# A change to a kernel

A Trainium2 kernel in raw Bass. Each change is traced through the code before it is run; then its result is given, and at the end why.

## The inputs

The reference program's inputs, by name, type and shape:

~~~text
x: float32 [4, 512, 512]
ctx_1024: float32 [4, 512, 256]
g_xattn: float32 [1]
g_ffn: float32 [1]
L0_xattn_in_proj_w: float32 [512, 256]
L0_xattn_conv_w: float32 [512, 4]
L0_xattn_conv_b: float32 [512]
L0_xattn_x_proj_w: float32 [48, 512]
L0_xattn_dt_proj_w: float32 [512, 16]
L0_xattn_dt_proj_b: float32 [512]
L0_xattn_A_log: float32 [512, 16]
L0_xattn_D: float32 [512]
L0_ffn_gate_w: float32 [8, 512]
L0_ffn_wd: float32 [8, 128, 512]
L0_ffn_bd: float32 [8, 128]
L0_ffn_wu: float32 [8, 512, 128]
L0_ffn_bu: float32 [8, 512]
L0_ffn_ws_d: float32 [128, 512]
L0_ffn_bs_d: float32 [128]
L0_ffn_ws_u: float32 [512, 128]
L0_ffn_bs_u: float32 [512]
~~~

## The kernel

This version passes the check below.

~~~python
from contextlib import ExitStack
import concourse.bass as bass
from concourse import mybir
ALU = mybir.AluOpType
ACT = mybir.ActivationFunctionType
F32 = mybir.dt.float32
BF16 = mybir.dt.bfloat16
U32 = mybir.dt.uint32
P = 128
NB = 4
L = 512
DM = 512
DCTX = 256
KC = DCTX // P
NW = DM // P
NS = 16
PAIR = 2
NG = NS // PAIR
GB = NW * NG
R = 16
TAPS = 4
NX = 8
NE = NX + 1
NT = L // P
RING = 4
LAG = 2
LOW = 64
EPS = 1e-5
DMA = 16
PARTS = 3
NC = PARTS * NX
POOL_CONSTS = 8 + PARTS + NX
ROUTE_STEPS = 19
PREP_JOBS = {
    (0, 1): [("in_proj", 0)], (1, 1): [("in_proj", 1)], (2, 1): [("in_proj", 2)], (2, 3): [("in_proj", 3)],
    (3, 0): [("x_proj", 0)],
}
CONVS = {(0, 3): 0, (1, 3): 1, (2, 3): 2, (2, 5): 3}
SILUS = {(0, 4): 0, (1, 4): 1, (2, 4): 2, (2, 7): 3}
DT_GROUP = 3
FFN_JOBS = {
    (0, 4): [("mean", 0)], (0, 7): [("var", 0)],
    (1, 2): [("logits", 0), ("down", 0)], (1, 4): [("down", 1)], (1, 5): [("comb", 0), ("down", 2)],
    (1, 6): [("down", 3)], (1, 7): [("down", 4)],
    (2, 0): [("down", 5)], (2, 1): [("down", 6)], (2, 2): [("down", 7)], (2, 4): [("down", 8)],
    (2, 5): [("mix", 0), ("mix", 1)], (2, 6): [("mix", 2)], (2, 7): [("mix", 3), ("mix", 4)],
    (3, 0): [("mix", 5), ("mix", 6)], (3, 1): [("mix", 7), ("up", 0)],
    (3, 3): [("up", 1)], (3, 5): [("up", 2)], (3, 6): [("up", 3)],
}
GELUS = [((2, 4), 0, 5), ((2, 7), 5, NE)]
SQUARE_SLOT = (0, 6)
def jobs_of_slot(b, c, g):
    jobs = []
    if g == DT_GROUP and (b_scan(b) or c == NW - 1) and not is_int(b, NB) and not (is_int(b, NB - 1) and c == NW - 1):
        jobs.append(("dt", c))
    if b_prep(b):
        jobs += PREP_JOBS.get((c, g), [])
    if b_ffn(b):
        jobs += FFN_JOBS.get((c, g), [])
    return jobs
def outs_of_slot(b, c, g, later=1):
    k = NG * c + g - later
    return jobs_of_slot(b, k // NG, k % NG) if k >= 0 else []
def is_int(b, value):
    return isinstance(b, int) and b == value
def b_prep(b):
    return not (isinstance(b, int) and b >= NB - 1)
def b_ffn(b):
    return not (isinstance(b, int) and b <= 0)
def b_scan(b):
    return not (isinstance(b, int) and (b < 0 or b == NB))
def jobs_of_body(b):
    return [j for c in range(NW) for g in range(NG) for j in jobs_of_slot(b, c, g)]
BEFORE_FIRST = len(jobs_of_body(-1))
BEFORE_FULL = BEFORE_FIRST + len(jobs_of_body(0))
PER_FULL = len(jobs_of_body(1))
assert PER_FULL % 2 == 0
ORDER = {b: jobs_of_body(b) for b in range(-1, NB + 1)}
BEFORE = {-1: 0, 0: BEFORE_FIRST, NB: BEFORE_FULL + (NB - 2) * PER_FULL + len(ORDER[NB - 1])}
BEFORE.update({b: BEFORE_FULL + (b - 1) * PER_FULL for b in range(1, NB)})
def work(b, name, k=0):
    if isinstance(b, int):
        j = BEFORE[b] + ORDER[b].index((name, k))
        return j % 2, j // 2 + 1
    j = BEFORE_FULL - PER_FULL + ORDER[1].index((name, k))
    return j % 2, b * (PER_FULL // 2) + (j // 2 + 1)
def mamba_moe_kernel(nc, x, xT, ctxT, g_xattn, g_ffn, in_wT, conv_w, conv_b, xp_wT, dt_wT, dt_b, A_log, D,
                     gate_wT, wdT, bdT, wuT, bu, ws_dT, bs_d, ws_uT, bs_u, out):
    bc_dram = nc.dram_tensor("bc_scratch", (NB, 2 * NS, L), F32, kind="Internal").ap()
    x2_dram = nc.dram_tensor("x2_scratch", (NB, DM, L), F32, kind="Internal").ap()
    with ExitStack() as ctx:
        def sb(name, shape, dt=F32):
            return ctx.enter_context(nc.sbuf_tensor(name, shape, dt))
        def sem(name):
            return ctx.enter_context(nc.semaphore(name))
        decay = ctx.enter_context(nc.psum_tensor("decay", [P, 2, PAIR, L], F32))
        du = ctx.enter_context(nc.psum_tensor("du", [P, L], F32))
        y = ctx.enter_context(nc.psum_tensor("y", [P, L], F32))
        wk = ctx.enter_context(nc.psum_tensor("wk", [P, 2, L], F32))
        in_w = sb("in_w", [P, KC, DM])
        xp_w = sb("xp_w", [P, NW, R + 2 * NS])
        rows_w = sb("rows_w", [LOW + NC + 1, DM])
        dt_w, b_up = rows_w[0:R, :], rows_w[LOW:LOW + NC + 1, :]
        gate_w = sb("gate_w", [P, NW, NX])
        w_down = sb("w_down", [P, NW, NE, P])
        w_up = sb("w_up", [P, NE, DM])
        conv_taps = sb("conv_taps", [P, NW, TAPS])
        conv_bias = sb("conv_bias", [P, NW])
        dt_bias = sb("dt_bias", [P, NW])
        d_skip = sb("d_skip", [P, NW])
        b_down = sb("b_down", [P, NE])
        a_neg = sb("a_neg", [P, NW, NS])
        gates = sb("gates", [P, 2])
        ident = sb("ident", [P, P])
        mean_w = sb("mean_w", [P, P])
        sel = sb("sel", [NC, NX], BF16)
        expert_no = sb("expert_no", [P, NX])
        consts = sb("consts", [P, 3])
        eps, minus_half, minus_one = (consts[:, k:k + 1] for k in range(3))
        ctx_in = sb("ctx_in", [P, KC, L])
        xpad = sb("xpad", [P, TAPS - 1 + L])
        u = sb("u", [P, NW + 1, L])
        rows_in = sb("rows_in", [LOW + NC + 1, L])
        x_dbl, combT = rows_in[0:R + 2 * NS, :], rows_in[LOW:LOW + NC + 1, :]
        comb_parts = sb("comb_parts", [NC, L], BF16)
        sp_e = sb("sp_e", [P, L])
        sp_w = sb("sp_w", [P, L])
        sp_l = sb("sp_l", [P, L])
        delta = sb("delta", [P, 2, L])
        bc = sb("bc", [P, NG, 2, PAIR, L])
        z = sb("z", [P, 2, L])
        z_stat = sb("z_stat", [P, 6])
        z_mv = sb("z_mv", [P, 2])
        z_ln = sb("z_ln", [P, 4])
        ring = sb("ring", [P, RING, PAIR, L])
        x_res = sb("x_res", [P, L])
        x2 = sb("x2", [P, NW, L])
        xn = sb("xn", [P, NW, L])
        h = sb("h", [P, NE, L])
        logit = sb("logit", [P, NT, NX])
        top = sb("top", [P, NT, NX])
        top_no = sb("top_no", [P, NT, NX], U32)
        top_f = sb("top_f", [P, NT, 2])
        share = sb("share", [P, 4, NT, 1])
        pick = sb("pick", [P, 3, NT, NX])
        part16 = sb("part16", [P, NT, NX], BF16)
        parts = sb("parts", [P, NT, PARTS, NX])
        x_out = sb("x_out", [P, 2, L])
        ssm_loaded = sem("ssm_loaded")
        ffn_loaded = sem("ffn_loaded")
        pool_consts = sem("pool_consts")
        dve_consts = sem("dve_consts")
        act_consts = sem("act_consts")
        ctx_loaded = sem("ctx_loaded")
        z_loaded = [sem(f"z_loaded{k}") for k in range(2)]
        res_loaded = sem("res_loaded")
        u_copied = sem("u_copied")
        xdbl_stored = sem("xdbl_stored")
        b_loaded = [sem(f"b_loaded{k}") for k in range(NG)]
        c_loaded = [sem(f"c_loaded{k}") for k in range(NG)]
        x2_stored = sem("x2_stored")
        x2_loaded = [sem(f"x2_loaded{k}") for k in range(2)]
        out_stored = [sem(f"out_stored{k}") for k in range(2)]
        filled = [sem(f"filled{k}") for k in range(2)]
        drained = [sem(f"drained{k}") for k in range(2)]
        u_ready = sem("u_ready")
        softplus = sem("softplus")
        sp_fix = sem("sp_fix")
        sp_sum = sem("sp_sum")
        delta_ready = sem("delta_ready")
        du_ready = sem("du_ready")
        exp_ready = sem("exp_ready")
        outer_ready = sem("outer_ready")
        scanned = sem("scanned")
        weighted = sem("weighted")
        skipped = sem("skipped")
        paired = sem("paired")
        summed = sem("summed")
        conv_step = sem("conv_step")
        z_stats = sem("z_stats")
        z_scale = sem("z_scale")
        siluz_ready = sem("siluz_ready")
        gated = sem("gated")
        x2_ready = sem("x2_ready")
        squared = sem("squared")
        rstd_step = sem("rstd_step")
        route_step = sem("route_step")
        route_exp = sem("route_exp")
        gelu_done = sem("gelu_done")
        passed = sem("passed")
        block = ctx.enter_context(nc.Block())
        N_SSM = 9
        N_FFN = 9 + PARTS
        def wait(eng, s, value):
            if not isinstance(value, int) or value > 0:
                eng.wait_ge(s, value)
        def wait_filled(eng, b, name, k=0):
            bank, n = work(b, name, k)
            eng.wait_ge(filled[bank], n)
            return bank
        def wait_drained(eng, b, name, k=0):
            bank, n = work(b, name, k)
            eng.wait_ge(drained[bank], n)
        def apart(eng):
            eng.sem_inc(passed, 1)
        def u_place(c):
            return NW if c == NW - 1 else c
        def u_there(eng, b, c):
            if c == NW - 1:
                eng.wait_ge(u_copied, DMA * (b + 1))
            else:
                eng.wait_ge(u_ready, NW * b + c + 1)
        def each_batch(eng, body):
            body(-1)
            body(0)
            with eng.Fori(1, NB - 1) as b:
                body(b)
            body(NB - 1)
            body(NB)
        @block.sync
        def _(sp):
            def load_ctx(m):
                sp.dma_start(ctx_in[:], ctxT[m].rearrange("(k p) l -> p k l", p=P)).then_inc(ctx_loaded, DMA)
            def load_z(bb, c):
                wait(sp, gated, NW * bb + c - 1)
                apart(sp)
                sp.dma_start(z[:, c % 2, :], x[bb, c * P:(c + 1) * P, :]).then_inc(z_loaded[c % 2], DMA)
            def load_bc(m, g):
                wait(sp, outer_ready, GB * (m - 1) + GB - NG + g + 1)
                wait(sp, weighted, GB * (m - 1) + GB - NG + g + 1)
                apart(sp)
                for k, s in ((0, b_loaded[g]), (1, c_loaded[g])):
                    rows = bc_dram[m, k * NS + PAIR * g:k * NS + PAIR * g + PAIR, :].rearrange("n l -> (n l)")
                    sp.dma_start(bc[:, g, k].rearrange("p n l -> p (n l)"),
                                 rows.rearrange("(o f) -> o f", o=1).broadcast_to([P, PAIR * L])).then_inc(s, DMA)
            def reload_x2(m, d):
                wait(sp, x2_stored, DMA * (m + 1))
                wait(sp, out_stored[d % 2], DMA * (2 * m + d // 2))
                apart(sp)
                sp.dma_start(x_out[:, d % 2, :], x2_dram[m, d * P:(d + 1) * P, :]).then_inc(x2_loaded[d % 2], DMA)
            def store_out(b, m, d):
                wait_drained(sp, b, "up", d)
                apart(sp)
                sp.dma_start(out[m, d * P:(d + 1) * P, :], x_out[:, d % 2, :]).then_inc(out_stored[d % 2], DMA)
            load_ctx(0)
            sp.dma_start(in_w[:], in_wT.rearrange("(k p) e -> p k e", p=P)).then_inc(ssm_loaded, DMA)
            sp.dma_start(conv_taps[:], conv_w).then_inc(ssm_loaded, DMA)
            sp.dma_start(conv_bias[:], conv_b).then_inc(ssm_loaded, DMA)
            sp.dma_start(xp_w[:], xp_wT.rearrange("(c p) k -> p c k", p=P)).then_inc(ssm_loaded, DMA)
            sp.dma_start(dt_w, dt_wT).then_inc(ssm_loaded, DMA)
            sp.dma_start(dt_bias[:], dt_b).then_inc(ssm_loaded, DMA)
            sp.dma_start(a_neg[:], A_log).then_inc(ssm_loaded, DMA)
            sp.dma_start(d_skip[:], D).then_inc(ssm_loaded, DMA)
            sp.dma_start(gates[:, 0:1], g_xattn.rearrange("(o f) -> o f", o=1).broadcast_to([P, 1])).then_inc(ssm_loaded, DMA)
            load_z(0, 0)
            def load_ffn_weights():
                sp.dma_start(gates[:, 1:2], g_ffn.rearrange("(o f) -> o f", o=1).broadcast_to([P, 1])).then_inc(ffn_loaded, DMA)
                sp.dma_start(gate_w[:], gate_wT.rearrange("(k p) x -> p k x", p=P)).then_inc(ffn_loaded, DMA)
                sp.dma_start(w_down[:, :, 0:NX, :], wdT.rearrange("(k p) x j -> p k x j", p=P)).then_inc(ffn_loaded, DMA)
                sp.dma_start(w_down[:, :, NX, :], ws_dT.rearrange("(k p) j -> p k j", p=P)).then_inc(ffn_loaded, DMA)
                sp.dma_start(w_up[:, 0:NX, :], wuT).then_inc(ffn_loaded, DMA)
                sp.dma_start(w_up[:, NX, :], ws_uT).then_inc(ffn_loaded, DMA)
                sp.dma_start(b_down[:, 0:NX], bdT).then_inc(ffn_loaded, DMA)
                sp.dma_start(b_down[:, NX:NE], bs_d.rearrange("(p o) -> p o", o=1)).then_inc(ffn_loaded, DMA)
                for k in range(PARTS):
                    sp.dma_start(b_up[k * NX:(k + 1) * NX, :], bu).then_inc(ffn_loaded, DMA)
                sp.dma_start(b_up[NC:NC + 1, :], bs_u.rearrange("(o d) -> o d", o=1)).then_inc(ffn_loaded, DMA)
            def copy_u(b):
                wait(sp, gated, NW * b)
                sp.wait_ge(u_ready, NW * (b + 1))
                apart(sp)
                sp.dma_start(u[:, NW, :], u[:, NW - 1, :]).then_inc(u_copied, DMA)
            def body(b):
                m = b - 1
                if b_prep(b) and not is_int(b, -1):
                    sp.wait_ge(u_ready, NW * (b + 1))
                    apart(sp)
                    load_ctx(b + 1)
                for c in range(NW):
                    if b_scan(b) and c == 1:
                        copy_u(b)
                    if b_ffn(b) and c == 3:
                        reload_x2(m, 2)
                        store_out(b, m, 1)
                        reload_x2(m, 3)
                    if b_scan(b):
                        if not (is_int(b, NB - 1) and c == NW - 1):
                            load_z(b + (c + 1) // NW, (c + 1) % NW) if c < NW - 1 else load_z(b + 1, 0)
                        wait(sp, x2_ready, NW * b + c)
                        apart(sp)
                        sp.dma_start(x_res[:], xT[b, c * P:(c + 1) * P, :]).then_inc(res_loaded, DMA)
                    if b_ffn(b) and c == 0:
                        wait(sp, x2_ready, NW * (m + 1))
                        apart(sp)
                        sp.dma_start(x2_dram[m].rearrange("(k p) l -> p k l", p=P), x2[:]).then_inc(x2_stored, DMA)
                    if b_ffn(b) and c == 1:
                        reload_x2(m, 0)
                        reload_x2(m, 1)
                    if b_ffn(b) and c == 2:
                        store_out(b, m, 0)
                    if b_prep(b) and c == 3:
                        wait_drained(sp, b, "x_proj")
                        apart(sp)
                        sp.dma_start(bc_dram[b + 1], x_dbl[R:R + 2 * NS, :]).then_inc(xdbl_stored, DMA)
                        sp.wait_ge(xdbl_stored, DMA * (b + 2))
                        for g in range(NG):
                            load_bc(b + 1, g)
                            if b_ffn(b) and g == 3:
                                store_out(b, m, 2)
                            if b_ffn(b) and g == 6:
                                store_out(b, m, 3)
                    elif b_ffn(b) and c == 3:
                        store_out(b, m, 2)
                        store_out(b, m, 3)
                if is_int(b, -1):
                    load_ffn_weights()
            each_batch(sp, body)
            for k in range(2):
                sp.wait_ge(out_stored[k], DMA * 2 * NB)
        @block.gpsimd
        def _(pool):
            made = [0]
            def link(ins):
                made[0] += 1
                ins.then_inc(pool_consts, 1)
                pool.wait_ge(pool_consts, made[0])
            link(nc.gpsimd.memset(ident[:], 0.0))
            link(nc.gpsimd.affine_select(out=ident[:], in_=ident[:], compare_op=ALU.not_equal, fill=1.0, base=0,
                                         pattern=[[-1, P]], channel_multiplier=1))
            link(nc.gpsimd.memset(mean_w[:], 1.0 / DM))
            link(nc.gpsimd.memset(combT, 1.0))
            link(nc.gpsimd.memset(sel[:], 0.0))
            for k in range(PARTS):
                link(nc.gpsimd.affine_select(out=sel[:], in_=sel[:], compare_op=ALU.not_equal, fill=1.0, base=-k * NX,
                                             pattern=[[-1, NX]], channel_multiplier=1))
            for k, value in enumerate((EPS, -0.5, -1.0)):
                link(nc.gpsimd.memset(consts[:, k:k + 1], value))
            for k in range(NX):
                link(nc.gpsimd.memset(expert_no[:, k:k + 1], float(k)))
            assert made[0] == POOL_CONSTS
            def softplus_sum(w, par):
                pool.wait_ge(softplus, 3 * w + 3)
                pool.wait_ge(sp_fix, 2 * w + 2)
                nc.gpsimd.tensor_tensor(sp_l[:], sp_l[:], sp_w[:], ALU.add).then_inc(sp_sum, 1)
                pool.wait_ge(sp_sum, w + 1)
                nc.gpsimd.tensor_tensor(delta[:, par, :], delta[:, par, :], sp_l[:], ALU.add).then_inc(delta_ready, 1)
            def z_affine(w):
                pool.wait_ge(z_stats, 2 * w + 2)
                wait(pool, siluz_ready, w)
                nc.gpsimd.tensor_tensor(z_ln[:, 0:1], z_mv[:, 1:2], eps, ALU.add)
                nc.gpsimd.tensor_tensor(z_ln[:, 1:2], z_mv[:, 0:1], minus_one, ALU.mult).then_inc(z_scale, 1)
                pool.wait_ge(z_scale, 3 * w + 1)
                nc.gpsimd.tensor_tensor(z_ln[:, 2:3], z_ln[:, 0:1], minus_half, ALU.pow).then_inc(z_scale, 1)
                pool.wait_ge(z_scale, 3 * w + 2)
                nc.gpsimd.tensor_tensor(z_ln[:, 3:4], z_ln[:, 1:2], z_ln[:, 2:3], ALU.mult).then_inc(z_scale, 1)
            def residual(w, c):
                pool.wait_ge(gated, w + 1)
                pool.wait_ge(res_loaded, DMA * (w + 1))
                nc.gpsimd.tensor_tensor(x2[:, c, :], x2[:, c, :], x_res[:], ALU.add).then_inc(x2_ready, 1)
            def body(b):
                for c in range(NW):
                    w = NW * b + c
                    for g in range(NG):
                        if b_scan(b):
                            i = GB * b + NG * c + g
                            slot = (NG * c + g) % RING
                            if g == 1:
                                z_affine(w)
                            pool.wait_ge(scanned, i + 1)
                            if c == 0:
                                pool.wait_ge(c_loaded[g], DMA * (b + 1))
                            nc.gpsimd.tensor_tensor(ring[:, slot], ring[:, slot], bc[:, g, 1], ALU.mult).then_inc(weighted, 1)
                        if g == 3 and (b_scan(b) and not is_int(b, 0) or is_int(b, 0) and c > 0 or is_int(b, NB) and c == 0):
                            residual(w - 1, (c - 1) % NW)
                        if ("dt", c) in outs_of_slot(b, c, g, 2):
                            softplus_sum(w + 1, (c + 1) % 2)
            each_batch(pool, body)
        @block.scalar
        def _(act):
            act.wait_ge(ssm_loaded, DMA * N_SSM)
            nc.scalar.activation(a_neg[:], a_neg[:], ACT.Exp).then_inc(act_consts, 1)
            nc.scalar.activation(gates[:, 0:1], gates[:, 0:1], ACT.Tanh).then_inc(act_consts, 1)
            act.wait_ge(pool_consts, POOL_CONSTS)
            act.wait_ge(dve_consts, 2)
            def exps(b, c, g):
                w, i = NW * b + c, GB * b + NG * c + g
                if g == 0:
                    act.wait_ge(delta_ready, w + 1)
                wait(act, scanned, i - 1)
                for n in range(PAIR):
                    last = nc.scalar.activation(decay[:, g % 2, n, 1:L], delta[:, c % 2, 1:L], ACT.Exp,
                                                scale=a_neg[:, c, PAIR * g + n:PAIR * g + n + 1])
                last.then_inc(exp_ready, 1)
            def in_proj_out(b, c):
                bank = wait_filled(act, b, "in_proj", c)
                wait(act, conv_step, (TAPS - 1) * (NW * (b + 1) + c))
                nc.scalar.activation(xpad[:, TAPS - 1:], wk[:, bank, :], ACT.Copy)
                if not is_int(b, -1):
                    if c == NW - 1:
                        act.wait_ge(u_copied, DMA * (b + 1))
                    else:
                        act.wait_ge(skipped, NW * b + c + 1)
                nc.scalar.activation(u[:, c, :], wk[:, bank, :], ACT.Identity, scale=conv_taps[:, c, TAPS - 1:TAPS],
                                     bias=conv_bias[:, c:c + 1]).then_inc(drained[bank], 1)
            def silu_u(b, c):
                act.wait_ge(conv_step, (TAPS - 1) * (NW * (b + 1) + c + 1))
                nc.scalar.activation(u[:, c, :], u[:, c, :], ACT.Silu).then_inc(u_ready, 1)
            def silu_z(b, c):
                w = NW * b + c
                act.wait_ge(z_scale, 3 * w + 3)
                nc.scalar.activation(z[:, c % 2, :], z[:, c % 2, :], ACT.Silu, scale=z_ln[:, 2:3],
                                     bias=z_ln[:, 3:4]).then_inc(siluz_ready, 1)
            def dt_softplus(b, c):
                w, cn = NW * b + c + 1, (c + 1) % NW
                bank = wait_filled(act, b, "dt", c)
                wait(act, sp_fix, 2 * w)
                wait(act, softplus, 3 * w)
                nc.scalar.activation(sp_e[:], wk[:, bank, :], ACT.Abs, bias=dt_bias[:, cn:cn + 1]).then_inc(softplus, 1)
                wait(act, du_ready, w - 1)
                wait(act, exp_ready, NG * (w - 1))
                nc.scalar.activation(delta[:, cn % 2, :], wk[:, bank, :], ACT.Relu, bias=dt_bias[:, cn:cn + 1]).then_inc(drained[bank], 1)
                act.wait_ge(softplus, 3 * w + 1)
                nc.scalar.activation(sp_e[:], sp_e[:], ACT.Exp, scale=-1.0).then_inc(softplus, 1)
                act.wait_ge(softplus, 3 * w + 2)
                wait(act, delta_ready, w)
                nc.scalar.activation(sp_l[:], sp_e[:], ACT.Ln, bias=1.0).then_inc(softplus, 1)
            def jobs_out(b, c, g):
                m = b - 1
                for name, k in outs_of_slot(b, c, g):
                    if name == "in_proj":
                        in_proj_out(b, k)
                    if name == "x_proj":
                        bank = wait_filled(act, b, name)
                        wait(act, xdbl_stored, DMA * (b + 1))
                        nc.scalar.activation(x_dbl, wk[0:R + 2 * NS, bank, :], ACT.Copy).then_inc(drained[bank], 1)
                    if name == "dt":
                        dt_softplus(b, k)
                    if name == "var":
                        bank = wait_filled(act, b, name)
                        nc.scalar.activation(wk[:, bank, :], wk[:, bank, :], ACT.Ln, bias=eps).then_inc(rstd_step, 1)
                        act.wait_ge(rstd_step, 2 * m + 1)
                        nc.scalar.activation(wk[:, bank, :], wk[:, bank, :], ACT.Exp, scale=-0.5).then_inc(rstd_step, 1)
                    if name == "logits":
                        act.wait_ge(route_step, ROUTE_STEPS * m + 4)
                        nc.scalar.activation(share[:, 1], share[:, 0], ACT.Exp).then_inc(route_exp, 1)
                    if name == "comb":
                        bank = wait_filled(act, b, name)
                        nc.scalar.activation(combT[0:NC, :], wk[0:NC, bank, :], ACT.Copy)
                        nc.scalar.activation(comb_parts[:], wk[0:NC, bank, :], ACT.Copy).then_inc(drained[bank], 1)
                    if name == "down":
                        bank = wait_filled(act, b, name, k)
                        nc.scalar.activation(h[:, k, :], wk[:, bank, :], ACT.Identity, bias=b_down[:, k:k + 1]).then_inc(drained[bank], 1)
                if b_ffn(b) and (c, g) == SQUARE_SLOT:
                    wait_drained(act, b, "mean")
                    wait(act, out_stored[(NW - 1) % 2], DMA * 2 * m)
                    nc.scalar.activation(h[:, 0:NW, :], xn[:], ACT.Square).then_inc(squared, 1)
            def gelus(b, c, g):
                for slot, first, end in GELUS:
                    if b_ffn(b) and slot == (c, g):
                        for j in range(end - 2, end):
                            wait_drained(act, b, "down", j)
                        nc.scalar.activation(h[:, first:end, :], h[:, first:end, :], ACT.Gelu).then_inc(gelu_done, 1)
            def body(b):
                if is_int(b, 0):
                    act.wait_ge(ffn_loaded, DMA * N_FFN)
                    nc.scalar.activation(gates[:, 1:2], gates[:, 1:2], ACT.Tanh).then_inc(act_consts, 1)
                for c in range(NW):
                    for g in range(NG):
                        if b_scan(b):
                            if g < NG - 1:
                                exps(b, c, g + 1)
                            elif c < NW - 1:
                                exps(b, c + 1, 0)
                            elif not is_int(b, NB - 1):
                                exps(b + 1, 0, 0)
                        jobs_out(b, c, g)
                        if b_scan(b) and g == 4:
                            silu_z(b, c)
                        if b_prep(b) and (c, g) in SILUS:
                            silu_u(b, SILUS[c, g])
                        gelus(b, c, g)
                if is_int(b, -1):
                    exps(0, 0, 0)
            each_batch(act, body)
        @block.vector
        def _(dve):
            nc.vector.memset(xpad[:, 0:TAPS - 1], 0.0)
            nc.vector.memset(decay[:, :, :, 0:1], 0.0).then_inc(dve_consts, 1)
            dve.wait_ge(act_consts, 1)
            nc.vector.tensor_scalar(a_neg[:], a_neg[:], -1.0, None, ALU.mult).then_inc(dve_consts, 1)
            def delta_u(b, c):
                w = NW * b + c
                dve.wait_ge(delta_ready, w + 1)
                u_there(dve, b, c)
                wait(dve, outer_ready, NG * w)
                nc.vector.tensor_tensor(du[:], delta[:, c % 2, :], u[:, u_place(c), :], ALU.mult).then_inc(du_ready, 1)
                dve.wait_ge(du_ready, w + 1)
            def group(b, c, g):
                i = GB * b + NG * c + g
                slot = (NG * c + g) % RING
                if c == 0:
                    dve.wait_ge(b_loaded[g], DMA * (b + 1))
                if g % 2 == 0:
                    wait(dve, summed, (GB // 2) * b + (NG * c + g - RING) // 2 + 1)
                else:
                    wait(dve, paired, (GB // 2) * b + (NG * c + g - 1 - RING) // 2 + 1)
                nc.vector.tensor_tensor(ring[:, slot], du[:, None, :].broadcast_to([P, PAIR, L]), bc[:, g, 0],
                                        ALU.mult).then_inc(outer_ready, 1)
                dve.wait_ge(outer_ready, i + 1)
                dve.wait_ge(exp_ready, i + 1)
                states = ring[:, slot].rearrange("p n l -> p (n l)")
                nc.vector.tensor_tensor_scan(states, decay[:, g % 2].rearrange("p n l -> p (n l)"), states, 0.0,
                                             ALU.mult, ALU.add).then_inc(scanned, 1)
            def skip(b, c):
                w, slot = NW * b + c, NG * c % RING
                dve.wait_ge(weighted, NG * w + 1)
                nc.vector.scalar_tensor_tensor(ring[:, slot, 0, :], u[:, u_place(c), :], d_skip[:, c:c + 1],
                                               ring[:, slot, 0, :], ALU.mult, ALU.add).then_inc(skipped, 1)
            def add_pair(b, k):
                slot = k % RING
                dve.wait_ge(weighted, GB * b + k + 2)
                if k % NG == 0:
                    dve.wait_ge(skipped, NW * b + k // NG + 1)
                nc.vector.tensor_tensor(ring[:, slot], ring[:, slot], ring[:, slot + 1], ALU.add).then_inc(paired, 1)
            def conv(b, c):
                wait_drained(dve, b, "in_proj", c)
                for k in range(TAPS - 1):
                    nc.vector.scalar_tensor_tensor(u[:, c, :], xpad[:, k:k + L], conv_taps[:, c, k:k + 1], u[:, c, :],
                                                   ALU.mult, ALU.add).then_inc(conv_step, 1)
                    if k < TAPS - 2:
                        dve.wait_ge(conv_step, (TAPS - 1) * (NW * (b + 1) + c) + k + 1)
            def stats_z(b, c):
                w = NW * b + c
                dve.wait_ge(z_loaded[c % 2], DMA * (2 * b + c // 2 + 1))
                wait(dve, z_scale, 3 * w)
                nc.vector.bn_stats(z_stat[:], z[:, c % 2, :]).then_inc(z_stats, 1)
                dve.wait_ge(z_stats, 2 * w + 1)
                apart(dve)
                nc.vector.bn_aggr(z_mv[:], z_stat[:]).then_inc(z_stats, 1)
            def gate(b, c):
                w = NW * b + c
                dve.wait_ge(summed, NG // 2 * (w + 1))
                dve.wait_ge(siluz_ready, w + 1)
                if not is_int(b, 0):
                    dve.wait_ge(x2_stored, DMA * b)
                nc.vector.scalar_tensor_tensor(x2[:, c, :], y[:], gates[:, 0:1], z[:, c % 2, :], ALU.mult,
                                               ALU.mult).then_inc(gated, 1)
            def softplus_fix(b, c):
                w = NW * b + c + 1
                dve.wait_ge(softplus, 3 * w + 2)
                wait(dve, delta_ready, w)
                nc.vector.tensor_scalar(sp_w[:], sp_e[:], 1.0, -1.0, ALU.add, ALU.add).then_inc(sp_fix, 1)
                dve.wait_ge(sp_fix, 2 * w + 1)
                nc.vector.scalar_tensor_tensor(sp_w[:], sp_w[:], -1.0, sp_e[:], ALU.mult, ALU.add).then_inc(sp_fix, 1)
            def centre(b):
                bank = wait_filled(dve, b, "mean")
                nc.vector.tensor_tensor(xn[:], x2[:], wk[:, bank, None, :].broadcast_to([P, NW, L]),
                                        ALU.subtract).then_inc(drained[bank], 1)
                wait_drained(dve, b, "mean")
            def normalise(b):
                m = b - 1
                bank, _ = work(b, "var")
                dve.wait_ge(rstd_step, 2 * m + 2)
                dve.wait_ge(squared, m + 1)
                nc.vector.tensor_tensor(xn[:], xn[:], wk[:, bank, None, :].broadcast_to([P, NW, L]),
                                        ALU.mult).then_inc(drained[bank], 1)
            def route(b):
                m = b - 1
                steps = [0]
                def link(ins):
                    steps[0] += 1
                    ins.then_inc(route_step, 1)
                    dve.wait_ge(route_step, ROUTE_STEPS * m + steps[0])
                def over_experts(t):
                    return t.broadcast_to([P, NT, NX])
                bank = wait_filled(dve, b, "logits")
                nc.vector.tensor_copy(logit[:].rearrange("p t x -> p (t x)"), wk[:, bank, 0:NT * NX]).then_inc(drained[bank], 1)
                wait_drained(dve, b, "logits")
                apart(dve)
                for t in range(NT):
                    last = nc.vector.max(top[:, t, :], logit[:, t, :])
                link(last)
                apart(dve)
                for t in range(NT):
                    last = nc.vector.max_index(top_no[:, t, :], top[:, t, :], logit[:, t, :])
                link(last)
                link(nc.vector.tensor_copy(top_f[:], top_no[:, :, 0:2]))
                link(nc.vector.tensor_tensor(share[:, 0], top[:, :, 1:2], top[:, :, 0:1], ALU.subtract))
                numbers = expert_no[:, None, :].broadcast_to([P, NT, NX])
                link(nc.vector.tensor_tensor(pick[:, 0], numbers, over_experts(top_f[:, :, 0:1]), ALU.is_equal))
                link(nc.vector.tensor_tensor(pick[:, 1], numbers, over_experts(top_f[:, :, 1:2]), ALU.is_equal))
                dve.wait_ge(route_exp, m + 1)
                link(nc.vector.tensor_scalar(share[:, 2], share[:, 1], 1.0, None, ALU.add))
                link(nc.vector.reciprocal(share[:, 2], share[:, 2]))
                link(nc.vector.tensor_tensor(share[:, 3], share[:, 1], share[:, 2], ALU.mult))
                link(nc.vector.tensor_tensor(pick[:, 0], pick[:, 0], over_experts(share[:, 2]), ALU.mult))
                link(nc.vector.tensor_tensor(pick[:, 1], pick[:, 1], over_experts(share[:, 3]), ALU.mult))
                link(nc.vector.tensor_tensor(pick[:, 2], pick[:, 0], pick[:, 1], ALU.add))
                link(nc.vector.tensor_copy(part16[:], pick[:, 2]))
                link(nc.vector.tensor_copy(parts[:, :, 0, :], part16[:]))
                link(nc.vector.tensor_tensor(pick[:, 2], pick[:, 2], parts[:, :, 0, :], ALU.subtract))
                link(nc.vector.tensor_copy(part16[:], pick[:, 2]))
                link(nc.vector.tensor_copy(parts[:, :, 1, :], part16[:]))
                link(nc.vector.tensor_tensor(parts[:, :, 2, :], pick[:, 2], parts[:, :, 1, :], ALU.subtract))
                link(nc.vector.tensor_copy(top_f[:, :, 0:1], share[:, 0]))
                assert steps[0] == ROUTE_STEPS
            def mix(b, k):
                m = b - 1
                bank = wait_filled(dve, b, "mix", k)
                dve.wait_ge(gelu_done, len(GELUS) * m + (1 if k < GELUS[0][2] else 2))
                nc.vector.tensor_tensor(h[:, k, :], h[:, k, :], wk[:, bank, :], ALU.mult).then_inc(drained[bank], 1)
            def up_out(b, d):
                m = b - 1
                bank = wait_filled(dve, b, "up", d)
                dve.wait_ge(x2_loaded[d % 2], DMA * (2 * m + d // 2 + 1))
                nc.vector.scalar_tensor_tensor(x_out[:, d % 2, :], wk[:, bank, :], gates[:, 1:2], x_out[:, d % 2, :],
                                               ALU.mult, ALU.add).then_inc(drained[bank], 1)
            def body(b):
                for c in range(NW):
                    for g in range(NG):
                        if g == 2 and (b_scan(b) and not is_int(b, 0) or is_int(b, 0) and c > 0 or is_int(b, NB) and c == 0):
                            if c == 0:
                                gate(b - 1, NW - 1)
                            else:
                                gate(b, c - 1)
                        if b_scan(b):
                            if g == 0:
                                delta_u(b, c)
                            group(b, c, g)
                            if g == 0:
                                stats_z(b, c)
                            if g == 1:
                                skip(b, c)
                        if g % 2 == 0:
                            k = NG * c + g - LAG
                            if k >= 0 and b_scan(b):
                                add_pair(b, k)
                            elif k < 0 and b_ffn(b):
                                add_pair(b - 1, GB + k)
                        if b_prep(b) and (c, g) in CONVS:
                            conv(b, CONVS[c, g])
                        if ("dt", c) in outs_of_slot(b, c, g, 2):
                            softplus_fix(b, c)
                        for name, k in outs_of_slot(b, c, g):
                            if name == "mean":
                                centre(b)
                            if name == "var":
                                normalise(b)
                            if name == "logits":
                                route(b)
                            if name == "mix":
                                mix(b, k)
                            if name == "up":
                                up_out(b, k)
                if is_int(b, 0):
                    dve.wait_ge(act_consts, 3)
            dve.wait_ge(act_consts, 2)
            each_batch(dve, body)
        @block.tensor
        def _(pe):
            pe.wait_ge(ssm_loaded, DMA * N_SSM)
            pe.wait_ge(pool_consts, POOL_CONSTS)
            def sum_pair(b, k):
                slot, first, last = k % RING, k % NG == 0, k % NG == NG - 2
                if first:
                    wait(pe, gated, NW * b + k // NG)
                pe.wait_ge(paired, (GB // 2) * b + k // 2 + 1)
                for n in range(PAIR):
                    add = nc.tensor.matmul(y[:], ident[:], ring[:, slot, n, :], start=first and n == 0,
                                           stop=last and n == PAIR - 1)
                add.then_inc(summed, 1)
            def job(b, name, k):
                m = b - 1
                bank, n = work(b, name, k)
                wait(pe, drained[bank], n - 1)
                o = wk[:, bank, :]
                if name == "in_proj":
                    if k == 0:
                        pe.wait_ge(ctx_loaded, DMA * (b + 2))
                    for j in range(KC):
                        last = nc.tensor.matmul(o, in_w[:, j, k * P:(k + 1) * P], ctx_in[:, j, :], start=j == 0, stop=j == KC - 1)
                if name == "x_proj":
                    pe.wait_ge(u_ready, NW * (b + 2))
                    for j in range(NW):
                        last = nc.tensor.matmul(o[0:R + 2 * NS, :], xp_w[:, j, :], u[:, j, :], start=j == 0, stop=j == NW - 1)
                if name == "dt":
                    if k == NW - 1:
                        wait_drained(pe, b, "x_proj")
                    kn = (k + 1) % NW
                    last = nc.tensor.matmul(o, dt_w[:, kn * P:(kn + 1) * P], x_dbl[0:R, :], start=True, stop=True)
                if name == "mean":
                    pe.wait_ge(x2_ready, NW * b)
                    for j in range(NW):
                        last = nc.tensor.matmul(o, mean_w[:], x2[:, j, :], start=j == 0, stop=j == NW - 1)
                if name == "var":
                    pe.wait_ge(squared, m + 1)
                    for j in range(NW):
                        last = nc.tensor.matmul(o, mean_w[:], h[:, j, :], start=j == 0, stop=j == NW - 1)
                if name == "logits":
                    wait_drained(pe, b, "var")
                    for t in range(NT):
                        for j in range(NW):
                            last = nc.tensor.matmul(o[:, t * NX:(t + 1) * NX], xn[:, j, t * P:(t + 1) * P], gate_w[:, j, :],
                                                    start=j == 0, stop=j == NW - 1)
                if name == "comb":
                    pe.wait_ge(route_step, ROUTE_STEPS * b)
                    for t in range(NT):
                        last = nc.tensor.transpose(o[0:NC, t * P:(t + 1) * P],
                                                   parts[:, t].rearrange("p i x -> p (i x)"), ident[:])
                if name == "down":
                    for j in range(NW):
                        last = nc.tensor.matmul(o, w_down[:, j, k, :], xn[:, j, :], start=j == 0, stop=j == NW - 1)
                if name == "mix":
                    if k == 0:
                        wait_drained(pe, b, "comb")
                    last = nc.tensor.matmul(o, sel[:, k:k + 1].broadcast_to([NC, P]), comb_parts[:], start=True, stop=True)
                if name == "up":
                    if k == 0:
                        for j in range(NX - 2, NX):
                            wait_drained(pe, b, "mix", j)
                        pe.wait_ge(gelu_done, len(GELUS) * b)
                    for j in range(NE):
                        nc.tensor.matmul(o, w_up[:, j, k * P:(k + 1) * P], h[:, j, :], start=j == 0, stop=False)
                    last = nc.tensor.matmul(o, b_up[:, k * P:(k + 1) * P], combT, start=False, stop=True)
                last.then_inc(filled[bank], 1)
            def body(b):
                for c in range(NW):
                    for g in range(NG):
                        k = NG * c + g - LAG
                        if k % 2 == 0 and k >= 0 and b_scan(b):
                            sum_pair(b, k)
                        elif k % 2 == 0 and k < 0 and b_ffn(b):
                            sum_pair(b - 1, GB + k)
                        for name, j in jobs_of_slot(b, c, g):
                            job(b, name, j)
                if is_int(b, 0):
                    pe.wait_ge(ffn_loaded, DMA * N_FFN)
            each_batch(pe, body)
_INS = ['x', 'xT', 'ctxT', 'g_xattn', 'g_ffn', 'in_wT', 'conv_w', 'conv_b', 'xp_wT', 'dt_wT', 'dt_b', 'A_log', 'D',
        'gate_wT', 'wdT', 'bdT', 'wuT', 'bu', 'ws_dT', 'bs_d', 'ws_uT', 'bs_u']
def kernel(x, ctx_1024, g_xattn, g_ffn, L0_xattn_in_proj_w, L0_xattn_conv_w, L0_xattn_conv_b, L0_xattn_x_proj_w,
           L0_xattn_dt_proj_w, L0_xattn_dt_proj_b, L0_xattn_A_log, L0_xattn_D, L0_ffn_gate_w, L0_ffn_wd, L0_ffn_bd,
           L0_ffn_wu, L0_ffn_bu, L0_ffn_ws_d, L0_ffn_bs_d, L0_ffn_ws_u, L0_ffn_bs_u):
    import numpy as np
    import concourse.bacc as bacc
    from concourse.bass_utils import run_bass_kernel_spmd
    def by_partition(t):
        t = np.asarray(t)
        return np.swapaxes(t.reshape((NW, P) + t.shape[1:]), 0, 1)
    laid = {
        'x': x, 'xT': np.transpose(x, (0, 2, 1)), 'ctxT': np.transpose(ctx_1024, (0, 2, 1)),
        'g_xattn': g_xattn, 'g_ffn': g_ffn, 'in_wT': np.transpose(L0_xattn_in_proj_w),
        'conv_w': by_partition(L0_xattn_conv_w), 'conv_b': by_partition(L0_xattn_conv_b), 'xp_wT': np.transpose(L0_xattn_x_proj_w),
        'dt_wT': np.transpose(L0_xattn_dt_proj_w), 'dt_b': by_partition(L0_xattn_dt_proj_b), 'A_log': by_partition(L0_xattn_A_log),
        'D': by_partition(L0_xattn_D), 'gate_wT': np.transpose(L0_ffn_gate_w), 'wdT': np.transpose(L0_ffn_wd, (2, 0, 1)),
        'bdT': np.transpose(L0_ffn_bd), 'wuT': np.transpose(L0_ffn_wu, (2, 0, 1)), 'bu': L0_ffn_bu,
        'ws_dT': np.transpose(L0_ffn_ws_d), 'bs_d': L0_ffn_bs_d, 'ws_uT': np.transpose(L0_ffn_ws_u),
        'bs_u': L0_ffn_bs_u,
    }
    nc = bacc.Bacc("TRN2", target_bir_lowering=False, num_devices=1)
    arrays, args = {}, []
    for name in _INS:
        a = np.ascontiguousarray(laid[name])
        arrays[f"in_{name}"] = a
        args.append(nc.dram_tensor(f"in_{name}", a.shape, mybir.dt.from_np(a.dtype), kind="ExternalInput").ap())
    out = nc.dram_tensor("out_T", (NB, DM, L), F32, kind="ExternalOutput").ap()
    mamba_moe_kernel(nc, *args, out)
    r = run_bass_kernel_spmd(nc, [arrays], core_ids=[0])
    return np.ascontiguousarray(np.transpose(r.results[0]["out_T"], (0, 2, 1)))
~~~

## The check

Each version is built for the chip and then run in the instruction-level simulator with its race detector on. The run must end, and the outputs must be finite and agree with the reference within bounds. A version can fail by a data race, a semaphore race, a deadlock, NaN or inf, wrong values, a read of memory that it has not written, or a refusal by the build. The simulator fills memory that was never written with NaN and refuses most reads of bytes that still belong to an earlier tile.

## Change 1, to the kernel above

~~~diff
--- before.py
+++ after.py
@@ -32,23 +32,24 @@
 POOL_CONSTS = 8 + PARTS + NX
 ROUTE_STEPS = 19
 PREP_JOBS = {
-    (0, 1): [("in_proj", 0)], (1, 1): [("in_proj", 1)], (2, 1): [("in_proj", 2)], (2, 3): [("in_proj", 3)],
-    (3, 0): [("x_proj", 0)],
+    (0, 1): [("in_proj", 0)], (1, 1): [("in_proj", 1)], (2, 1): [("in_proj", 2)], (2, 5): [("in_proj", 3)],
+    (3, 1): [("x_proj", 0)],
 }
-CONVS = {(0, 3): 0, (1, 3): 1, (2, 3): 2, (2, 5): 3}
+CONVS = {(0, 3): 0, (1, 3): 1, (2, 3): 2, (2, 6): 3}
 SILUS = {(0, 4): 0, (1, 4): 1, (2, 4): 2, (2, 7): 3}
 DT_GROUP = 3
 FFN_JOBS = {
-    (0, 4): [("mean", 0)], (0, 7): [("var", 0)],
-    (1, 2): [("logits", 0), ("down", 0)], (1, 4): [("down", 1)], (1, 5): [("comb", 0), ("down", 2)],
-    (1, 6): [("down", 3)], (1, 7): [("down", 4)],
-    (2, 0): [("down", 5)], (2, 1): [("down", 6)], (2, 2): [("down", 7)], (2, 4): [("down", 8)],
-    (2, 5): [("mix", 0), ("mix", 1)], (2, 6): [("mix", 2)], (2, 7): [("mix", 3), ("mix", 4)],
-    (3, 0): [("mix", 5), ("mix", 6)], (3, 1): [("mix", 7), ("up", 0)],
-    (3, 3): [("up", 1)], (3, 5): [("up", 2)], (3, 6): [("up", 3)],
+    (0, 3): [("mean", 0)], (0, 6): [("var", 0)],
+    (1, 0): [("logits", 0), ("down", 0)], (1, 1): [("down", 1)], (1, 2): [("down", 2)], (1, 3): [("down", 3), ("comb", 0)],
+    (1, 4): [("down", 4)], (1, 5): [("down", 5), ("mix", 0)], (1, 6): [("down", 6), ("mix", 1)],
+    (1, 7): [("down", 7), ("mix", 2)], (2, 0): [("down", 8), ("mix", 3)], (2, 1): [("mix", 4)],
+    (2, 2): [("mix", 5), ("mix", 6)], (2, 3): [("mix", 7)],
+    (2, 4): [("up", 0)], (2, 7): [("up", 1)], (3, 2): [("up", 2)], (3, 5): [("up", 3)],
 }
-GELUS = [((2, 4), 0, 5), ((2, 7), 5, NE)]
-SQUARE_SLOT = (0, 6)
+UP_STARTS = {(2, 3): 0, (2, 6): 1, (3, 0): 2, (3, 4): 3}
+UP_SPLIT = 4
+GELUS = [((1, 4), 0, UP_SPLIT), ((2, 1), UP_SPLIT, NE)]
+SQUARE_SLOT = (0, 5)
 def jobs_of_slot(b, c, g):
     jobs = []
     if g == DT_GROUP and (b_scan(b) or c == NW - 1) and not is_int(b, NB) and not (is_int(b, NB - 1) and c == NW - 1):
@@ -366,12 +367,13 @@
                             slot = (NG * c + g) % RING
                             if g == 1:
                                 z_affine(w)
+                        if g == 2 and (b_scan(b) and not is_int(b, 0) or is_int(b, 0) and c > 0 or is_int(b, NB) and c == 0):
+                            residual(w - 1, (c - 1) % NW)
+                        if b_scan(b):
                             pool.wait_ge(scanned, i + 1)
                             if c == 0:
                                 pool.wait_ge(c_loaded[g], DMA * (b + 1))
                             nc.gpsimd.tensor_tensor(ring[:, slot], ring[:, slot], bc[:, g, 1], ALU.mult).then_inc(weighted, 1)
-                        if g == 3 and (b_scan(b) and not is_int(b, 0) or is_int(b, 0) and c > 0 or is_int(b, NB) and c == 0):
-                            residual(w - 1, (c - 1) % NW)
                         if ("dt", c) in outs_of_slot(b, c, g, 2):
                             softplus_sum(w + 1, (c + 1) % 2)
             each_batch(pool, body)
@@ -716,23 +718,35 @@
                     last = nc.tensor.matmul(o, sel[:, k:k + 1].broadcast_to([NC, P]), comb_parts[:], start=True, stop=True)
                 if name == "up":
                     if k == 0:
-                        for j in range(NX - 2, NX):
-                            wait_drained(pe, b, "mix", j)
+                        wait_mixed(b, bank, UP_SPLIT, NX)
                         pe.wait_ge(gelu_done, len(GELUS) * b)
-                    for j in range(NE):
-                        nc.tensor.matmul(o, w_up[:, j, k * P:(k + 1) * P], h[:, j, :], start=j == 0, stop=False)
-                    last = nc.tensor.matmul(o, b_up[:, k * P:(k + 1) * P], combT, start=False, stop=True)
+                    for j in range(UP_SPLIT, NE):
+                        last = nc.tensor.matmul(o, w_up[:, j, k * P:(k + 1) * P], h[:, j, :], start=False, stop=j == NE - 1)
                 last.then_inc(filled[bank], 1)
+            def wait_mixed(b, bank, first, end):
+                last = [k for k in range(first, end) if work(b, "mix", k)[0] != bank]
+                if last:
+                    wait_drained(pe, b, "mix", last[-1])
+            def start_up(b, k):
+                bank, n = work(b, "up", k)
+                wait(pe, drained[bank], n - 1)
+                if k == 0:
+                    wait_mixed(b, bank, 0, UP_SPLIT)
+                nc.tensor.matmul(wk[:, bank, :], b_up[:, k * P:(k + 1) * P], combT, start=True, stop=False)
+                for j in range(UP_SPLIT):
+                    nc.tensor.matmul(wk[:, bank, :], w_up[:, j, k * P:(k + 1) * P], h[:, j, :], start=False, stop=False)
             def body(b):
                 for c in range(NW):
                     for g in range(NG):
+                        for name, j in jobs_of_slot(b, c, g):
+                            job(b, name, j)
+                        if b_ffn(b) and (c, g) in UP_STARTS:
+                            start_up(b, UP_STARTS[c, g])
                         k = NG * c + g - LAG
                         if k % 2 == 0 and k >= 0 and b_scan(b):
                             sum_pair(b, k)
                         elif k % 2 == 0 and k < 0 and b_ffn(b):
                             sum_pair(b - 1, GB + k)
-                        for name, j in jobs_of_slot(b, c, g):
-                            job(b, name, j)
                 if is_int(b, 0):
                     pe.wait_ge(ffn_loaded, DMA * N_FFN)
             each_batch(pe, body)
~~~

### Trace

1. The hunks in diff order.
 - Tables: `in_proj 3` moves to (2,5), `x_proj` to (3,1), conv 3 to (2,6). FFN jobs move earlier. `UP_STARTS` and `UP_SPLIT = 4` are new. The gelus become h[0:4] at (1,4) and h[4:9] at (2,1). The square moves to (0,5).
 - Pool: `residual` moves from after the weighting at g == 3 to before it at g == 2.
 - PE `up`: split into `start_up` (bias rows and h[0:4]) and the job (h[4:9]). `wait_mixed` is new.
 - PE body: jobs, then `start_up`, then `sum_pair`, where `sum_pair` came first.

2. Job numbers, full body. 0 in_proj0, 1 dt0, 2 mean, 3 var, 4 logits, 5 down0, 6 in_proj1, 7 down1, 8 down2, 9 dt1, 10 down3, 11 comb, 12 down4, 13 down5, 14 mix0, 15 down6, 16 mix1, 17 down7, 18 mix2, 19 down8, 20 mix3, 21 in_proj2, 22 mix4, 23 mix5, 24 mix6, 25 dt2, 26 mix7, 27 up0, 28 in_proj3, 29 up1, 30 x_proj, 31 up2, 32 dt3, 33 up3. That is 34, so the even assertion holds. Body -1 has 6 jobs and body 0 has 9, so BEFORE_FULL = 15; odd numbers use bank 0. The symbolic j is -19 + index; floor division keeps n right: up0 at b = 1 gives 17 + 4 + 1 = 22, and (15+27)//2 + 1 = 22.

3. Does another job enter an up's bank between its start and its job? up0 (bank 0) starts at (2,3) after mix7 and its job is next. up1 starts at (2,6), after in_proj3 in bank 1. up2 starts at (3,0); x_proj, number 30, comes between in bank 1. up3 starts at (3,4), after dt3 in bank 1. Body 3 has 28 jobs from 83: up0..up3 are 24..27, with nothing between a start and its job. Body 4 has 25 from 111, up0 at 21, and is alike. `sum_pair` may come between, but writes y, another bank. By the Trainium skill's PSUM page a `first_mm` clears only its own bank; the bias matmul with `start=True` is first in the group, the rest add.

4. Does `start_up` write a bank still being read? It has `wait(pe, drained[bank], n - 1)`. For up0 in a full body that is dt2's drain, the Relu, behind the Abs on the same ACT queue. Closed by that wait.

5. Does PE read h before its mix is done? Full body: mix0..3 are 14, 16, 18, 20, all bank 1, so up0 in bank 0 waits for mix3. mix4..7 are 22, 23, 24, 26; the last outside bank 0 is mix7. mix5 in bank 0 is covered by the n - 1 wait. Body 3: up0 is in bank 1; mix0..3 (12, 14, 16, 18) are in bank 1 too, so the list is empty and n - 1 (dt2, number 22) covers them. mix4, 6, 7 are in bank 0, closed by mix7; mix5 by n - 1. Body 4: up0 in bank 0; mix3 and mix7 are waited for in bank 1, mix4 and mix6 are covered. h[8] is closed by `gelu_done` >= 2b.

6. Gelu waits: the first waits for down2 and down3, now 8 and 10, both bank 1. Are h[0] and h[1], drained on bank 0, covered? Their writers are earlier ACT instructions. The PSUM page calls the ScalarE queue strict FIFO and engine increments completion signals. The wait is on down3's completion, behind down0 and down1 in the FIFO, not on mere issue. The same holds for down7 and down8 (17 and 19) over h[4:9]. mix0..3 use threshold 1 and mix4..7 threshold 2, following `GELUS[0][2]` = 4.

7. Other h and comb users. Square at (0,5) waits for mean's drain (`centre`, DVE (0,4)) and `out_stored[1]` >= 32m, so the old up3 has read h. var at (0,6) waits `squared`. `start_up` reads combT at (2,3): mix0 on PE already waited for comb's drain, carried by the second of ACT's two copies. Row NC is the Pool memset's 1.0. `b_up` is covered by the `ffn_loaded` wait ending body 0.

8. Deadlock through PE's new order? DVE group at even slot s needs the pair from s-4, summed in PE slot s-2. A PE job in slot s waits at most for outputs handled by ACT or DVE in slot s, or s+1 for comb and start up0 at odd slots. ACT slot s+1 first issues exps for s+2, needing scans through slot s, thus PE only through s-2. No cycle.
 - (1,1): in_proj1 waits for logits' drain, early in route; down1 waits for ACT's down0 after `route_step` + 4, which DVE reaches without PE.
 - (1,3): comb waits for dt1's drain at ACT (1,4), before ACT waits for comb filled.
 - (2,3): start up0 waits for dt2 at ACT (2,4); dt2 waits for mix5 at DVE (2,3).
 - (2,6): start up1 waits for up_out 0 at DVE (2,5), `sum_pair(20)` after it; DVE needs that sum at (3,0).
 - (3,0): start up2 waits for up_out 1 at DVE (3,0), whose group needs PE (2,6) only; the gate at (3,2) gets its sum later.

9. Pool residual at g == 2: it waits for `gated` w, made at DVE (c,2) before that slot's group. The gate needs sums at PE (c,0), needing weights through (c-1,7), already issued by Pool. mean at PE (0,3) needs `x2_ready` 4b from Pool (0,2), needing `sum_pair(b-1, 30)` at PE (0,0). No cycle.

10. SP order: reload 0 and 1 at c == 1 need only `x2_stored` and old stores. store 0 follows up0; c == 3 does reload 2, store 1, reload 3, before up_out 2 at (3,3). Residual 2 at Pool (3,2) needs the c == 2 x_res load, issued before store 0; z for c == 3 likewise. The x_proj drain at ACT (3,2) releases bc loads; store 2 and store 3 fall after g == 3 and 6, behind DVE (3,3) and (3,6). All progress.

11. Prep chain: in_proj3 at (2,5), ACT write of u at (2,6) after `u_copied`, conv 3 at DVE (2,6) on its drain, silu at ACT (2,7) after `conv_step`, x_proj at (3,1) on `u_ready`, dt3 at (3,3) on x_proj's drain. Body -1 follows the same slots, with no starts because `b_ffn` is false.

12. Semaphores: `drained[bank]` gets increments from ACT and DVE, but PE waits n - 1 before each next fill, so counts stay ordered, and a started up adds only its one job increment. Operands in `start_up` are those already used by `up`, so legality does not change.

13. Forecast: no fault was found. The riskiest new access is the early read of h[0:4] in `start_up`, above all in body 3, where `wait_mixed` waits for nothing; `wait(pe, drained[bank], n - 1)` closes it. A pass is expected.

Verdict before the run: it passes the check (chance of passing: 88 in 100).

### Result

The version passed the check.

## Why change 1 passed

A near version was refused by the build:

~~~text
AssertionError: 
  line 750, in _: each_batch(pe, body)
  line 219, in each_batch: body(NB - 1)
  line 742, in body: start_up(b, UP_STARTS[c, g])
  line 731, in start_up: assert work(b, "mix", UP_SPLIT - 1)[0] != bank
~~~

From that version to this one:

~~~diff
--- before.py
+++ after.py
@@ -719,16 +719,18 @@
                 if name == "up":
                     if k == 0:
-                        assert work(b, "mix", NX - 1)[0] != bank
-                        wait_drained(pe, b, "mix", NX - 1)
+                        wait_mixed(b, bank, UP_SPLIT, NX)
                         pe.wait_ge(gelu_done, len(GELUS) * b)
                     for j in range(UP_SPLIT, NE):
                         last = nc.tensor.matmul(o, w_up[:, j, k * P:(k + 1) * P], h[:, j, :], start=False, stop=j == NE - 1)
                 last.then_inc(filled[bank], 1)
+            def wait_mixed(b, bank, first, end):
+                last = [k for k in range(first, end) if work(b, "mix", k)[0] != bank]
+                if last:
+                    wait_drained(pe, b, "mix", last[-1])
             def start_up(b, k):
                 bank, n = work(b, "up", k)
                 wait(pe, drained[bank], n - 1)
                 if k == 0:
-                    assert work(b, "mix", UP_SPLIT - 1)[0] != bank
-                    wait_drained(pe, b, "mix", UP_SPLIT - 1)
+                    wait_mixed(b, bank, 0, UP_SPLIT)
                 nc.tensor.matmul(wk[:, bank, :], b_up[:, k * P:(k + 1) * P], combT, start=True, stop=False)
                 for j in range(UP_SPLIT):
~~~

The place that could most easily break is `start_up` reading h[0:4] before the `up` job runs, since banks alternate by job number and each body has its own job list. In the full body `up0` is job 42 counted from `BEFORE_FULL` = 15, bank 0, and `mix` 0 to 3 are 29, 31, 33, 35, all bank 1, so `wait_mixed` waits for mix 3.

In body 3, `BEFORE` is 83: `up0` is 107, bank 1, and `mix` 0 to 3 are 95, 97, 99, 101, also bank 1. There the near version's `assert work(b, "mix", UP_SPLIT - 1)[0] != bank` is false, which is what the message shows at `body(NB - 1)`. It is a Python assertion in the kernel's own code, so no program was built.

The passing version filters with `work(b, "mix", k)[0] != bank`, gets an empty list, and relies on `wait(pe, drained[bank], n - 1)`. That waits for job 105 (dt 2), the bank-1 job just before `up0`, whose fill had itself waited for earlier bank-1 drains, mix 3 included. The deciding rule is the code's own: a bank's drain count covers every earlier job in that bank. Running the near version without the assertion: not run.

The trace in hindsight. The forecast was right. Step 5 decided it: it found the empty `wait_mixed` list in body 3 and closed it with dt2's drain, index 22, job 105. The recount of steps 2 and 3 agrees: 34 jobs in a full body, 28 in body 3 from 83, 25 in body 4 from 111. Step 8's `sum_pair(20)` at (2,6) also recounts. The pass settles in the simulator the deadlock doubts of steps 8 to 10 and the bank and h reads of steps 3 to 7; it settles nothing about the chip.

To carry over. When jobs alternate over two banks and a job is started early, recompute the bank of each producer and of the consumer for every differing body, since a wait skipped for the same bank is safe only if the bank's own n - 1 drain wait, or another wait, covers that producer.
